# A change to a kernel

A Trainium2 kernel in raw Bass. Each change is traced through the code before it is run; then its result is given, and at the end why.

## The inputs

From the reference program:

~~~python
kernel_name = 'mk_flamingo_gated_d2_seqx_r4_91c05a'
~~~

The reference program's inputs, by name, type and shape:

~~~text
x: float32 [16, 256, 256]
ctx_1024: float32 [16, 256, 256]
g_xattn: float32 [2]
g_ffn: float32 [2]
L0_xattn_W_q: float32 [256, 1024]
L0_xattn_W_k: float32 [256, 64]
L0_xattn_W_v: float32 [256, 64]
L0_xattn_W_o: float32 [1024, 256]
L0_ffn_U1: float32 [256, 64]
L0_ffn_V1: float32 [64, 1024]
L0_ffn_b1: float32 [1024]
L0_ffn_U2: float32 [1024, 64]
L0_ffn_V2: float32 [64, 256]
L0_ffn_b2: float32 [256]
L1_xattn_Wq: float32 [256, 256]
L1_xattn_bq: float32 [256]
L1_xattn_Wk: float32 [256, 256]
L1_xattn_bk: float32 [256]
L1_xattn_Wv: float32 [256, 256]
L1_xattn_bv: float32 [256]
L1_ffn_w_gate: float32 [1024, 256]
L1_ffn_w_up: float32 [1024, 256]
L1_ffn_w_down: float32 [256, 1024]
~~~

## The kernel

This version passes the check below. Parts that the changes do not touch are left out, as marked.

~~~python
from contextlib import ExitStack
import concourse.bass as bass
from concourse import mybir
F32 = mybir.dt.float32
F32R = mybir.dt.float32r
BF16 = mybir.dt.bfloat16
ALU = mybir.AluOpType
ACT = mybir.ActivationFunctionType
AXX = mybir.AxisListType.X
P = 128
LN_EPS = 1e-5
CLIP = 1e-5
# ... lines 13 to 15 left out
def nth(n):
    return n + CREDIT
def flamingo(nc, x, ctx, g_xattn, g_ffn, Wq0, Wk0, Wv0, Wo0, U1, V1, b1, U2, V2, b2,
             Wq1, bq1, Wk1, bk1, Wv1, bv1, Wg, Wu, Wd, out):
    NB, SEQ, D = x.shape
    DK = Wk0.shape[1]
    PAIRS = Wq0.shape[1] // (2 * DK)
    FF = V1.shape[1]
    TB = SEQ // P
    KD = D // P
    KF = FF // P
    NT = NB * TB
    assert (SEQ, D, DK, PAIRS) == (256, 256, 64, 8) and NB % 2 == 0
    with ExitStack() as whole:
        def sb(name, shape, dt=F32, scope=whole):
            return scope.enter_context(nc.sbuf_tensor(name, shape, dt))
        def sem(name):
            return whole.enter_context(nc.semaphore(name))
        bank = [whole.enter_context(nc.psum_tensor(f"bank{i}", [P, 512], F32)) for i in range(8)]
        x_all = sb("x_all", [P, NT, D])
        ident = sb("ident", [P, P])
# ... lines 37 to 40 left out
        pool_goes, dve_goes, sp_goes = sem("pool_goes"), sem("dve_goes"), sem("sp_goes")
        def counted(name):
            s = sem(name)
            credits.append(s)
            return s
        const_done, const_mask = sem("const_done"), sem("const_mask")
        gates_in, gates_done = sem("gates_in"), sem("gates_done")
        w_in = [sem(f"w_in{i}") for i in range(4)]
        w_high, w_low = sem("w_high"), sem("w_low")
        def split_weights(block, parts, high_sem, low_sem, high0, low0, extra_sync=None, extra_act=None):
            @block.sync
            def _(sp):
                for loads, raw, high, low, landed in parts:
                    for dst, src in loads:
                        sp.dma_start(dst, src).then_inc(landed, 16)
                if extra_sync:
                    extra_sync(sp)
            @block.scalar
            def _(act):
                if extra_act:
                    extra_act(act)
                for loads, raw, high, low, landed in parts:
                    act.wait_ge(landed, 16 * len(loads))
                    act.activation(high, raw, ACT.Copy).then_inc(high_sem, 1)
            @block.vector
            def _(dve):
                for i, (loads, raw, high, low, landed) in enumerate(parts):
                    dve.wait_ge(high_sem, high0 + i + 1)
                    dve.tensor_tensor(low, raw, high.bitcast(F32), ALU.subtract).then_inc(low_sem, 1)
# ... lines 70 to 103 stand in the diff
                act.wait_ge(gates_in, 32)
                act.activation(gates[:, :], gates[:, :], ACT.Tanh).then_inc(gates_done, 1)
            @block.gpsimd
            def _(pool):
                pool.memset(ident[:, :], 0.0).then_inc(const_done, 1)
                pool.memset(mask[:, :], 0.0).then_inc(const_done, 1)
                pool.memset(half[:, :], -0.5).then_inc(const_done, 1)
                pool.wait_ge(const_done, 3)
                pool.affine_select(out=ident[:, :], in_=ident[:, :], compare_op=ALU.not_equal, fill=1.0,
                                   base=0, pattern=[[-1, P]], channel_multiplier=1).then_inc(const_done, 1)
                pool.affine_select(out=mask[:, P:2 * P], in_=mask[:, P:2 * P], compare_op=ALU.is_ge, fill=MASKED,
                                   base=0, pattern=[[-1, P]], channel_multiplier=1).then_inc(const_done, 1)
                pool.wait_ge(const_done, 5)
                pool.tensor_copy(ident16[:, :], ident[:, :]).then_inc(const_mask, 1)
# ... lines 118 to 128 stand in the diff
        stats6 = sb("stats6", [P, TB, 6], F32, p1)
        meanvar = sb("meanvar", [P, TB, 2], F32, p1)
        vare = sb("vare", [P, TB], F32, p1)
        rstd = sb("rstd", [P, TB], F32, p1)
# ... lines 133 to 138 stand in the diff
        rowsum = sb("rowsum", [P, 8, TB], F32, p1)
        rowinv = sb("rowinv", [P, 8, TB], F32, p1)
        BLK = 3 * P
        probs = sb("probs", [P, 8, BLK], F32, p1)
        probsT = sb("probsT", [P, 2, 2, BLK], F32, p1)
        oH, oL = (sb(n, [P, 2, SEQ], F32R, p1) for n in ("oH", "oL"))
        q_bank, s_bank, pT_bank, o_bank, wo_bank, prep_bank = (
            bank[0], bank[1:3], bank[3:5], bank[5], bank[6], bank[7])
        NPAIR = NB * PAIRS
        def there(b0, p):
            return not isinstance(b0, int) or 0 <= b0 * PAIRS + p < NPAIR
        def loop(eng, step):
            for r in range(-5, 1):
                step(0, r)
            with eng.Fori(0, NB // 2 - 1) as it:
                for r in range(1, 2 * PAIRS + 1):
                    step(it * 2, r)
            for r in range(1, 2 * PAIRS + 1):
# ... lines 157 to 166 stand in the diff
                def load(b, par):
                    if not isinstance(b, int) or b >= 2:
                        sp.wait_ge(stats_done, nth(b - 1))
                        sp.wait_ge(cT_mm, nth(b - 1))
                    sp.dma_start(x_all[:, bass.ds(b * TB, TB), :],
                                 x[bass.ds(b, 1), :, :].rearrange("a (t p) d -> p (a t) d", p=P)).then_inc(x_in[par], 16)
                    sp.dma_start(ctx_sb[:, par, :, :],
                                 ctx[bass.ds(b, 1), :, :].rearrange("a (t p) d -> p (a t) d", p=P)).then_inc(ctx_in[par], 16)
                load(0, 0)
                load(1, 1)
                with sp.Fori(1, NB // 2) as it:
# ... lines 178 to 180 left out
            def _(pool):
                def root(b):
                    pool.wait_ge(stats_done, nth(b + 1))
                    pool.sem_inc(pool_goes, 1)
                    pool.tensor_scalar(vare[:, :], meanvar[:, :, 1], LN_EPS, 1.0, ALU.add, ALU.mult).then_inc(var_eps, 1)
                    pool.wait_ge(var_eps, nth(b + 1))
                    pool.tensor_tensor(rstd[:, :], vare[:, :], half[:, 0:TB], ALU.pow).then_inc(rstd_done, 1)
                def normalise(b0, p, h):
                    r = (2 * p + h) % 8
                    pool.wait_ge(inv_done, nth(b0 * PAIRS + p + 1))
                    pool.sem_inc(pool_goes, 1)
                    pool.tensor_scalar(probs[:, r, 0:P], probs[:, r, 0:P], rowinv[:, r, 0:1], 1.0, ALU.mult, ALU.mult)
# ... lines 193 to 203 stand in the diff
            @block.scalar
            def _(act):
                def xT(b, par):
                    act.wait_ge(xT_mm, nth(b + 1))
                    act.activation(xTH[:, par, :, :], prep_bank[:, :].rearrange("p (k n) -> p k n", k=KD), ACT.Copy).then_inc(xT_high, 1)
                def cT(b):
                    act.wait_ge(cT_mm, nth(b + 1))
# ... lines 211 to 218 stand in the diff
                        rows = slice(h * DK, h * DK + DK)
                        act.activation(q_st[rows, p % 2, h, :], q_bank[rows, 0:SEQ], ACT.Copy,
                                       scale=DK ** -0.5).then_inc(q_high, 1)
                def exp(b0, p, h):
                    g = (b0 * PAIRS + p) * 2 + h
                    r = (2 * p + h) % 8
                    act.wait_ge(max_done, nth(g + 1))
                    act.activation(probs[:, r, 0:P], probs[:, r, 0:P], ACT.Exp, bias=negmax[:, r, 0:1], scale=-1.0,
                                   accum_out=rowsum[:, r, 0:1])
                    act.activation(probs[:, r, P:BLK], probs[:, r, P:BLK], ACT.Exp, bias=negmax[:, r, 1:2], scale=-1.0,
                                   accum_out=rowsum[:, r, 1:2]).then_inc(exp_done, 1)
                def pT(b0, p):
                    act.wait_ge(pT_mm, nth((b0 * PAIRS + p) * 2 + 2))
                    act.activation(probsT[:, p % 2, 1, :], pT_bank[1][:, 0:BLK], ACT.Copy).then_inc(pT_odd, 1)
                def o(b0, p):
# ... lines 234 to 242 stand in the diff
                    if there(b0, r + 5):
# ... lines 244 to 258 stand in the diff
                def stats(b, par):
                    dve.wait_ge(x_in[par], 16 * (b // 2 + 1) if isinstance(b, int) else (b - par) * 8 + 16)
                    dve.wait_ge(xn_done, nth(b))
                    for t in range(TB):
                        dve.bn_stats(stats6[:, t, :], x_all[:, b * TB + t, :])
                    dve.drain()
                    for t in range(TB):
                        i = dve.bn_aggr(meanvar[:, t, :], stats6[:, t, :])
                    i.then_inc(stats_done, 1)
                def layernorm(b):
                    dve.wait_ge(rstd_done, nth(b + 1))
                    dve.wait_ge(xT_mm, nth(b))
                    for t in range(TB):
                        i = dve.tensor_scalar(xn[:, t, :], x_all[:, b * TB + t, :], meanvar[:, t, 0:1], rstd[:, t:t + 1],
                                              ALU.subtract, ALU.mult)
                    i.then_inc(xn_done, 1)
                def low(sem_high, n, dst, src, high, sem_low):
                    dve.wait_ge(sem_high, nth(n))
                    dve.tensor_tensor(dst, src, high.bitcast(F32), ALU.subtract).then_inc(sem_low, 1)
                def xT(b, par):
                    low(xT_high, b + 1, xTL[:, par, :, :], prep_bank[:, :].rearrange("p (k n) -> p k n", k=KD),
                        xTH[:, par, :, :], xT_low)
                def cT(b):
# ... lines 282 to 288 stand in the diff
                        dve.wait_ge(q_high, nth((b0 * PAIRS + p) * 2 + h + 1))
                        dve.scalar_tensor_tensor(out=q_st[other, p % 2, h, :], in0=q_bank[rows, 0:SEQ], scalar=DK ** -0.5,
                                                 in1=q_st[rows, p % 2, h, :].bitcast(F32), op0=ALU.mult,
                                                 op1=ALU.subtract).then_inc(q_low, 1)
                def rowmax(b0, p, h):
                    r = (2 * p + h) % 8
                    u = b0 * PAIRS + p
                    dve.wait_ge(s_mm, nth(u * 2 + h + 1))
                    dve.wait_ge(pT_mm, nth((u - 4) * 2 + h + 1))
# ... lines 298 to 300 left out
                    dve.tensor_tensor_reduce(probs[:, r, P:BLK], s_bank[h][:, SEQ:2 * SEQ], mask[:, :], -1.0, -MASKED * 10,
# ... lines 302 to 306 left out
                def pT(b0, p):
                    dve.wait_ge(pT_mm, nth((b0 * PAIRS + p) * 2 + 1))
                    dve.tensor_copy(probsT[:, p % 2, 0, :], pT_bank[0][:, 0:BLK]).then_inc(pT_even, 1)
                def o(b0, p):
                    low(o_high, b0 * PAIRS + p + 1, oL[:, p % 2, :], o_bank[:, 0:SEQ], oH[:, p % 2, :], o_low)
                def residual(b):
                    dve.wait_ge(wo_mm, nth((b + 1) * PAIRS))
                    dve.scalar_tensor_tensor(out=x_all[:, bass.ds(b * TB, TB), :].rearrange("p t d -> p (t d)"),
                                             in0=wo_bank[:, :], scalar=gates[:, 0:1],
# ... lines 316 to 325 stand in the diff
                    if r % PAIRS == 0 and (not isinstance(b, int) or b >= 1):
# ... lines 327 to 350 stand in the diff
            def _(pe):
                def turn(src, k):
                    for t in range(TB):
                        i = pe.transpose(prep_bank[:, k * SEQ + t * P:k * SEQ + (t + 1) * P], src[:, t, k * P:(k + 1) * P], ident[:, :])
# ... lines 355 to 386 stand in the diff
                    if j == 0:
                        pe.wait_ge(xT_low, nth(b + 1))
                    pe.wait_ge(q_low, nth(2 * u))
                    cols = slice(j * P, (j + 1) * P)
                    n = 0
                    for k in range(KD):
                        for w, c in ((WqH, xTH), (WqL, xTH), (WqH, xTL)):
                            i = pe.matmul(q_bank[:, 0:SEQ], w[:, k, cols], c[:, par, k, :], start=(n == 0), stop=(n == 3 * KD - 1))
                            n += 1
                    i.then_inc(q_mm, 1)
                def scores(b0, p, h):
                    u = b0 * PAIRS + p
                    b, par, j = batch_of(b0, p)
                    if j == 0 and h == 0:
                        pe.wait_ge(kv_low, nth(b + 1))
                    pe.wait_ge(q_low, nth(2 * u + h + 1))
                    pe.wait_ge(max_done, nth(2 * u + h - 1))
                    for t in range(TB):
                        ps = s_bank[h][:, t * SEQ:(t + 1) * SEQ]
                        qt = q_st[:, p % 2, h, t * P:(t + 1) * P]
                        pe.matmul(ps, qt, kH[:, par, :], start=True, stop=False)
                        i = pe.matmul(ps, qt, kL[:, par, :], start=False, stop=True)
                    i.then_inc(s_mm, 1)
                def pT(b0, p, h):
                    u = b0 * PAIRS + p
                    pe.wait_ge(norm_done, nth(2 * u + h + 1))
                    pe.wait_ge((pT_even, pT_odd)[h], nth(u))
                    r = (2 * p + h) % 8
                    for n, c in enumerate((0, P, 2 * P)):
                        i = pe.transpose(pT_bank[h][:, n * P:(n + 1) * P], probs[:, r, c:c + P], ident[:, :])
                    i.then_inc(pT_mm, 1)
                def values(b0, p):
                    u = b0 * PAIRS + p
                    b, par, j = batch_of(b0, p)
# ... lines 421 to 426 stand in the diff
                                          probsT[:, p % 2, h, t * SEQ:t * SEQ + SEQ - t * P], start=(t == 0), stop=(t == 1))
                    i.then_inc(pv_mm, 1)
                def project(b0, p):
                    u = b0 * PAIRS + p
                    b, par, j = batch_of(b0, p)
                    pe.wait_ge(o_low, nth(u + 1))
                    if j == 0:
                        pe.wait_ge(x_done, nth(b))
                    n = 0
                    for t in range(TB):
                        for o, w in ((oH, WoH), (oH, WoL), (oL, WoH)):
                            i = pe.matmul(wo_bank[:, t * D:(t + 1) * D], o[:, p % 2, t * P:(t + 1) * P], w[:, j, :],
                                          start=(j == 0 and n == 0), stop=(j == PAIRS - 1), skip_group_check=True)
# ... lines 440 to 446 stand in the diff
                        scores(b0, r + 4, 0)
                    if there(b0, r + 2):
                        pT(b0, r + 2, 0)
                    if there(b0, r + 4):
                        scores(b0, r + 4, 1)
                    if there(b0, r + 2):
                        pT(b0, r + 2, 1)
                    if there(b0, r + 1):
# ... lines 455 to 469 stand in the diff
        CH = 512
        CT = CH // P
        NC = NT // CT
        p2 = ExitStack()
        U1H, U1L = (sb(n, [P, KD, 2 * R], F32R, p2) for n in ("U1H", "U1L"))
        V1H, V1L = (sb(n, [P, FF], F32R, p2) for n in ("V1H", "V1L"))
        V2H, V2L = (sb(n, [P, D], F32R, p2) for n in ("V2H", "V2L"))
        U2s = sb("U2s", [P, KF, R], F32, p2)
        b1T = sb("b1T", [P, KF], F32, p2)
        gb2 = sb("gb2", [P, D], F32, p2)
        raw = ExitStack()
        U1R = sb("U1R", [P, KD, 2 * R], F32, raw)
        V1R = sb("V1R", [P, FF], F32, raw)
        V2R = sb("V2R", [P, D], F32, raw)
        credits.clear()
        n_stats, n_eps, n_rstd, n_xn, n_bias = (counted(n) for n in ("n_stats", "n_eps", "n_rstd", "n_xn", "n_bias"))
        f_xT, f_xTH, f_xTL = counted("f_xT"), counted("f_xTH"), counted("f_xTL")
        f_p, f_pH, f_pL = counted("f_p"), counted("f_pH"), counted("f_pL")
        f_h, f_gelu, f_q, f_qH, f_qL = (counted(n) for n in ("f_h", "f_gelu", "f_q", "f_qH", "f_qL"))
        f_v, f_res = counted("f_v"), counted("f_res")
        second_credits = list(credits)
        w2_in = [sem(f"w2_in{i}") for i in range(4)]
        b2_scaled = sem("b2_scaled")
        with nc.Block() as block:
            def more_loads(sp):
                sp.dma_start(U2s[:, :, :], U2.rearrange("(j p) r -> p j r", p=P)).then_inc(w2_in[3], 16)
                sp.dma_start(b1T[:, :], b1.rearrange("(j p) -> p j", p=P), allow_slow_non_contiguous=True).then_inc(w2_in[3], 16)
                sp.dma_start(gb2[:, :], b2.partition_broadcast(P)).then_inc(w2_in[3], 16)
            @block.gpsimd
            def _(pool):
# ... lines 500 to 503 left out
            split_weights(block, [
                ([(U1R[:, :, 0:R], wq_view(U1)), (U1R[:, :, R:2 * R], wq_view(U1))],
# ... lines 506 to 508 left out
            ], w_high, w_low, 3, 3, more_loads)
        raw.close()
# ... lines 511 to 530 left out
        def inside(c0, k, n):
            return not isinstance(c0, int) or 0 <= c0 + k < n
        with nc.Block() as block:
            @block.gpsimd
            def _(pool):
# ... lines 536 to 550 left out
            def _(dve):
                def stats(c):
                    dve.wait_ge(n_xn, nth(c))
                    for t in range(CT):
                        dve.bn_stats(fst6[:, t, :], x_all[:, c * CT + t, :])
                    dve.drain()
                    for t in range(CT):
                        i = dve.bn_aggr(fmv[:, t, :], fst6[:, t, :])
                    i.then_inc(n_stats, 1)
                def layernorm(c):
                    dve.wait_ge(n_rstd, nth(c + 1))
                    dve.wait_ge(f_xT, nth(c))
                    for t in range(CT):
                        i = dve.tensor_scalar(fxn[:, t, :], x_all[:, c * CT + t, :], fmv[:, t, 0:1], frs[:, t:t + 1],
                                              ALU.subtract, ALU.mult)
                    i.then_inc(n_xn, 1)
                def step(c0, k):
                    if inside(c0, k - 1, NC):
                        c = c0 + k - 1
                        dve.wait_ge(f_qH, nth(c + 1))
                        dve.tensor_tensor(fqL[:, :], qq_bank[:, :], fqH[:, :].bitcast(F32), ALU.subtract).then_inc(f_qL, 1)
                    if inside(c0, k + 1, NC):
                        layernorm(c0 + k + 1)
# ... lines 574 to 581 left out
                    if inside(c0, k + 2, NC):
                        stats(c0 + k + 2)
                    if inside(c0, k + 1, NC):
                        c = c0 + k + 1
                        for j in range(KD):
                            dve.wait_ge(f_xTH, nth(KD * c + j + 1))
                            dve.tensor_tensor(fxL[:, j, :], x_bank[j][:, :], fxH[:, j, :].bitcast(F32), ALU.subtract).then_inc(f_xTL, 1)
                        dve.wait_ge(f_pH, nth(c + 1))
                        dve.tensor_tensor(fps[R:2 * R, (k + 1) % 2, :], p_bank[R:2 * R, :], fps[R:2 * R, (k + 1) % 2, :].bitcast(F32),
                                          ALU.subtract).then_inc(f_pL, 1)
                loop2(dve, step)
            @block.scalar
            def _(act):
# ... lines 595 to 597 left out
                def step(c0, k):
                    if inside(c0, k - 1, NC):
                        act.wait_ge(f_q, nth(c0 + k))
                        act.activation(fqH[:, :], qq_bank[:, :], ACT.Copy).then_inc(f_qH, 1)
                    for f in range(KF):
                        if inside(c0, k, NC):
                            gelu(c0 + k, f)
                        if f == 5 and inside(c0, k + 1, NC):
                            for j in range(KD):
                                act.wait_ge(f_xT, nth(c0 + k + 2))
                                act.activation(fxH[:, j, :], x_bank[j][:, :], ACT.Copy).then_inc(f_xTH, 1)
                    if inside(c0, k + 1, NC):
                        act.wait_ge(f_p, nth(c0 + k + 2))
                        act.activation(fps[:, (k + 1) % 2, :], p_bank[:, :], ACT.Copy).then_inc(f_pH, 1)
                loop2(act, step)
            @block.tensor
            def _(pe):
                def turn(c):
                    pe.wait_ge(n_xn, nth(c + 1))
                    pe.wait_ge(f_xTL, nth(KD * c))
                    for j in range(KD):
                        for t in range(CT):
                            i = pe.transpose(x_bank[j][:, t * P:(t + 1) * P], fxn[:, t, j * P:(j + 1) * P], ident[:, :])
# ... lines 621 to 630 left out
                def up1(c, par, f):
# ... lines 632 to 634 left out
                    cols = slice(f * P, (f + 1) * P)
                    pe.matmul(h_bank[f % 2][:, :], V1H[:, cols], fps[:, par, :], start=True, stop=False)
                    pe.matmul(h_bank[f % 2][:, :], V1L[:, cols], fps[:, par, :], start=False, stop=True).then_inc(f_h, 1)
                def down2(c, f):
# ... lines 639 to 641 left out
                    for g in (f, f + 1):
                        rows = slice((g % 2) * R, (g % 2) * R + R)
                        i = pe.matmul(qq_bank[rows, :], U2s[:, g, :], fh[:, g % 4, :], start=(g < 2), stop=(g >= KF - 2))
                    if f == KF - 2:
                        i.then_inc(f_q, 1)
                def up2(c):
                    pe.wait_ge(f_qL, nth(c + 1))
                    for j in range(2):
                        pe.wait_ge(f_res, nth(2 * (c - 1) + j + 1))
                        for t in range(2):
                            cols = slice((2 * j + t) * P, (2 * j + t + 1) * P)
# ... lines 653 to 677 left out
        raw = ExitStack()
        w3R = [sb(n, [P, KD, D], F32, raw) for n in ("wq3R", "wk3R", "wv3R")]
        credits.clear()
        m_stats, m_eps, m_rstd, m_xn = (counted(n) for n in ("m_stats", "m_eps", "m_rstd", "m_xn"))
        a_xT, a_xTH, a_xTL, a_cT, a_cTH, a_cTL = (counted(n) for n in ("a_xT", "a_xTH", "a_xTL", "a_cT", "a_cTH", "a_cTL"))
        a_k, a_kH, a_kL, a_q, a_qH, a_qL, a_v, a_vb = (counted(n) for n in ("a_k", "a_kH", "a_kL", "a_q", "a_qH", "a_qL", "a_v", "a_vb"))
        a_s, a_max, a_bias, a_exp, a_inv, a_pT, a_pTs, a_o, a_res = (counted(n) for n in (
            "a_s", "a_max", "a_bias", "a_exp", "a_inv", "a_pT", "a_pTs", "a_o", "a_res"))
        third_credits = list(credits)
        w3_in = [sem(f"w3_in{i}") for i in range(4)]
        c_in = [sem("c_in0"), sem("c_in1")]
        with nc.Block() as block:
            def more_loads(sp):
                sp.dma_start(bqT[:, :], bq1.rearrange("(j p) -> p j", p=P), allow_slow_non_contiguous=True).then_inc(w3_in[3], 16)
                sp.dma_start(bkT[:, :], bk1.rearrange("(j p) -> p j", p=P), allow_slow_non_contiguous=True).then_inc(w3_in[3], 16)
                sp.dma_start(bvB[:, :], bv1.partition_broadcast(P)).then_inc(w3_in[3], 16)
                sp.wait_ge(w3_in[3], 48)
            @block.gpsimd
            def _(pool):
                for s in third_credits:
                    pool.sem_inc(s, CREDIT)
            split_weights(block, [
                ([(w3R[i][:, :, :], wq_view(w))], w3R[i][:, :, :], w3[i][0][:, :, :], w3[i][1][:, :, :], w3_in[i])
                for i, w in enumerate((Wq1, Wk1, Wv1))], w_high, w_low, 6, 6, more_loads)
        raw.close()
# ... lines 703 to 709 left out
        axH, axL, acH, acL = (sb(n, [P, 2, KD, SEQ], F32R, p3) for n in ("axH", "axL", "acH", "acL"))
        akH, akL, aqH, aqL = (sb(n, [P, KD, SEQ], F32R, p3) for n in ("akH", "akL", "aqH", "aqL"))
# ... lines 712 to 716 left out
        ap_ = sb("ap", [P, TB, SEQ], F32, p3)
        apT = sb("apT", [P, TB, SEQ], F32, p3)
        xT_b, cT_b, k_b, q_b, v_b, s_b, pT_b, o_b = bank
        def loop3(eng, step):
            for k in range(-3, 0):
                step(0, k)
            with eng.Fori(0, (NB - 4) // 2) as it:
                for k in range(2):
                    step(it * 2, k)
            for k in range(4):
                step(NB - 4, k)
        def halves(t):
            return t[:, :].rearrange("p (k n) -> p k n", k=2)
        with nc.Block() as block:
            @block.sync
            def _(sp):
                def load(b, par):
                    sp.wait_ge(a_cT, nth(b - 1))
                    sp.dma_start(ctx3[:, par, :, :],
                                 ctx[bass.ds(b, 1), :, :].rearrange("a (t p) d -> p (a t) d", p=P)).then_inc(c_in[par], 16)
                with sp.Fori(0, NB // 2) as it:
# ... lines 738 to 740 left out
            def _(pool):
                def step(b0, k):
                    if inside(b0, k + 3, NB):
# ... lines 744 to 751 left out
            def _(act):
                def step(b0, k):
                    b, par = b0 + k, k % 2
                    if inside(b0, k + 2, NB):
                        act.wait_ge(a_xT, nth(b + 3))
                        act.activation(axH[:, par, :, :], halves(xT_b), ACT.Copy).then_inc(a_xTH, 1)
                        act.wait_ge(a_cT, nth(b + 3))
                        act.activation(acH[:, par, :, :], halves(cT_b), ACT.Copy).then_inc(a_cTH, 1)
                    if inside(b0, k + 1, NB):
                        act.wait_ge(a_k, nth(b + 2))
                        for m in range(KD):
                            act.activation(akH[:, m, :], k_b[:, m * SEQ:(m + 1) * SEQ], ACT.Identity, bias=bkT[:, m:m + 1]).then_inc(a_kH, 1)
                    if inside(b0, k, NB):
                        act.wait_ge(a_pT, nth(b + 1))
                        act.activation(apT[:, :, :], halves(pT_b), ACT.Copy).then_inc(a_pTs, 1)
                    if inside(b0, k + 1, NB):
                        act.wait_ge(a_q, nth(b + 2))
                        for m in range(KD):
                            act.activation(aqH[:, m, :], q_b[:, m * SEQ:(m + 1) * SEQ], ACT.Identity, bias=bqT[:, m:m + 1]).then_inc(a_qH, 1)
                        act.wait_ge(a_bias, nth(b + 2))
                        for t in range(TB):
                            act.activation(ap_[:, t, :], s_b[:, t * SEQ:(t + 1) * SEQ], ACT.Exp, bias=abias[:, t:t + 1],
# ... lines 774 to 776 left out
            def _(dve):
                def low(dst, src, high, done):
                    dve.tensor_tensor(dst, src, high.bitcast(F32), ALU.subtract).then_inc(done, 1)
                def low_biased(n, sem_high, dst, src, bias, high, done):
                    for m in range(KD):
                        dve.wait_ge(sem_high, nth(n + KD))
                        dve.scalar_tensor_tensor(out=dst[:, m, :], in0=src[:, m * SEQ:(m + 1) * SEQ], scalar=bias[:, m:m + 1],
                                                 in1=high[:, m, :].bitcast(F32), op0=ALU.add, op1=ALU.subtract).then_inc(done, 1)
                def step(b0, k):
                    b, par = b0 + k, k % 2
                    if inside(b0, k + 3, NB):
# ... lines 788 to 794 left out
                    if inside(b0, k + 2, NB):
                        dve.wait_ge(a_xTH, nth(b + 3))
                        low(axL[:, par, :, :], halves(xT_b), axH[:, par, :, :], a_xTL)
                        dve.wait_ge(a_cTH, nth(b + 3))
                        low(acL[:, par, :, :], halves(cT_b), acH[:, par, :, :], a_cTL)
                    if inside(b0, k + 1, NB):
                        low_biased(KD * (b + 1), a_kH, akL, k_b, bkT, akH, a_kL)
                        low_biased(KD * (b + 1), a_qH, aqL, q_b, bqT, aqH, a_qL)
                    if inside(b0, k, NB):
# ... lines 804 to 809 left out
                    if inside(b0, k + 1, NB):
                        dve.wait_ge(a_v, nth(b + 2))
                        dve.tensor_tensor(av[:, :, :], halves(v_b), bvB[:, :].unsqueeze(1).to_broadcast([P, TB, D]), ALU.add).then_inc(a_vb, 1)
                    if inside(b0, k + 3, NB):
                        dve.wait_ge(m_rstd, nth(b + 4))
                        dve.wait_ge(a_xT, nth(b + 3))
                        for t in range(TB):
                            i = dve.tensor_scalar(mxn[:, t, :], x_all[:, (b + 3) * TB + t, :], mmv[:, t, 0:1], mrs[:, t:t + 1],
                                                  ALU.subtract, ALU.mult)
                        i.then_inc(m_xn, 1)
                    if inside(b0, k + 1, NB):
# ... lines 821 to 832 left out
            def _(pe):
                def turn(dst, src):
                    for j in range(KD):
                        for t in range(TB):
                            i = pe.transpose(dst[:, j * SEQ + t * P:j * SEQ + (t + 1) * P], src[:, t, j * P:(j + 1) * P], ident[:, :])
                    return i
                def rows(dst, w, aH, aL, done):
                    for m in range(KD):
                        n = 0
                        for j in range(KD):
                            for wp, a in ((w[0], aH), (w[1], aH), (w[0], aL)):
                                i = pe.matmul(dst[:, m * SEQ:(m + 1) * SEQ], wp[:, j, m * P:(m + 1) * P], a[:, j, :],
# ... lines 845 to 847 left out
                def by_token(dst, aH, aL, wH, wL, done):
                    for t in range(TB):
                        n = 0
                        for j in range(KD):
                            for a, w in ((aH, wH), (aH, wL), (aL, wH)):
                                i = pe.matmul(dst[:, t * SEQ:(t + 1) * SEQ], a[:, j, t * P:(t + 1) * P], w[:, j, :],
# ... lines 854 to 856 left out
                def step(b0, k):
                    b, par = b0 + k, k % 2
                    nxt = 1 - par
                    if inside(b0, k + 2, NB):
# ... lines 861 to 863 left out
                        pe.wait_ge(c_in[par], 16 * ((b + 2) // 2 + 1) if isinstance(b, int) else (b0 + 2 + k - par) * 8 + 16)
                        pe.wait_ge(a_cTL, nth(b + 2))
                        turn(cT_b, ctx3[:, par, :, :]).then_inc(a_cT, 1)
                    if inside(b0, k + 1, NB):
                        pe.wait_ge(a_cTL, nth(b + 2))
                        pe.wait_ge(a_kL, nth(KD * (b + 1)))
                        rows(k_b, w3[1], acH[:, nxt, :, :], acL[:, nxt, :, :], a_k)
                    if inside(b0, k, NB):
                        pe.wait_ge(a_exp, nth(TB * (b + 1)))
                        pe.wait_ge(a_pTs, nth(b))
                        for j in range(TB):
                            for t in range(TB):
                                i = pe.transpose(pT_b[:, j * SEQ + t * P:j * SEQ + (t + 1) * P], ap_[:, t, j * P:(j + 1) * P], ident[:, :])
                        i.then_inc(a_pT, 1)
                    if inside(b0, k + 1, NB):
                        pe.wait_ge(a_xTL, nth(b + 2))
                        pe.wait_ge(a_qL, nth(KD * (b + 1)))
                        rows(q_b, w3[0], axH[:, nxt, :, :], axL[:, nxt, :, :], a_q)
                    if inside(b0, k, NB):
# ... lines 883 to 890 left out
                    if inside(b0, k + 1, NB):
# ... lines 892 to 905 left out
        raw = ExitStack()
        w4R = [sb(n, [P, 2048], F32, raw) for n in ("wgR", "wuR", "wdR")]
        w4T = [sb(n, [P, 2048], BF16, raw) for n in ("wgQ", "wuQ", "wdQ")]
        part = sb("part", [P, 3], F32, raw)
        wscale = sb("wscale", [P, 3], F32, raw)
        ones = sb("ones", [P, P], F32, raw)
        w4_in = [sem(f"w4_in{i}") for i in range(3)]
        t_part, t_tot, t_mean, t_quant, t_turn, t_ones = (sem(n) for n in ("t_part", "t_tot", "t_mean", "t_quant", "t_turn", "t_ones"))
        credits.clear()
        z_stats, z_eps, z_rstd, z_xn, z_max, z_dq, z_qa, z_qb = (counted(n) for n in (
            "z_stats", "z_eps", "z_rstd", "z_xn", "z_max", "z_dq", "z_qa", "z_qb"))
        z_dq0, z_h2, z_nm, z_rd = (counted(n) for n in ("z_dq0", "z_h2", "z_nm", "z_rd"))
        z_xT, z_xTs, z_g, z_u, z_silu, z_h, z_hmax, z_hdq = (counted(n) for n in (
            "z_xT", "z_xTs", "z_g", "z_u", "z_silu", "z_h", "z_hmax", "z_hdq"))
        z_ha, z_hb, z_hT, z_hTs, z_d, z_res = (counted(n) for n in ("z_ha", "z_hb", "z_hT", "z_hTs", "z_d", "z_res"))
        fourth_credits = list(credits)
        with nc.Block() as block:
            @block.sync
            def _(sp):
                for i, w in enumerate((Wg, Wu, Wd)):
                    sp.dma_start(w4R[i][:, :].rearrange("p (j n) -> p j n", n=w.shape[1]),
                                 w.rearrange("(j p) n -> p j n", p=P)).then_inc(w4_in[i], 16)
            @block.gpsimd
            def _(pool):
# ... lines 930 to 934 left out
            def _(dve):
# ... lines 936 to 951 left out
            def _(pe):
# ... lines 953 to 964 left out
            def _(act):
                for i, dst in enumerate((WgT, WuT, WdT)):
                    act.wait_ge(t_turn, i + 1)
                    flat = dst[:, :, :].rearrange("p a b -> p (a b)")
                    for n in range(2):
                        act.activation(flat[:, n * 1024:(n + 1) * 1024], bank[2 * i + n][:, :].bitcast(BF16), ACT.Copy)
        raw.close()
# ... lines 972 to 985 left out
        stored = [sem("stored0"), sem("stored1")]
# ... lines 987 to 995 left out
        with nc.Block() as block:
            @block.gpsimd
            def _(pool):
# ... lines 999 to 1023 left out
            def _(act):
                def step(i0, k):
# ... lines 1026 to 1040 left out
                    if inside(i0, k - 1, NT):
                        act.wait_ge(z_hT, nth(i))
                        act.wait_ge(z_d, nth(i - 1))
                        act.activation(zhT[:, :, :], hT_bank[:, :].bitcast(BF16).rearrange("p (k n) -> p k n", k=KF), ACT.Copy).then_inc(z_hTs, 1)
                loop4(act, step)
            @block.vector
            def _(dve):
# ... lines 1048 to 1102 left out
            def _(pe):
# ... lines 1104 to 1136 left out
            def _(sp):
                out_v = out.rearrange("b (t p) d -> p (b t) d", p=P)
                def store(b, half_, before):
                    sp.wait_ge(z_res, nth(TB * (b + 1)))
                    sp.sem_inc(sp_goes, 1)
                    if before is not None:
                        sp.wait_ge(stored[half_], before)
                    sp.dma_start(out_v[:, bass.ds(b * TB, TB), :], x_all[:, bass.ds(b * TB, TB), :]).then_inc(stored[half_], 16)
                store(0, 0, None)
                store(1, 1, None)
                with sp.Fori(1, NB // 2) as it:
                    store(it * 2, 0, it * 16)
                    store(it * 2 + 1, 1, it * 16)
                sp.wait_ge(stored[0], 16 * (NB // 2))
                sp.wait_ge(stored[1], 16 * (NB // 2))
# ... lines 1152 to 1171 left out
~~~

## The check

Each version is built for the chip and then run in the instruction-level simulator with its race detector on. The run must end, and the outputs must be finite and agree with the reference within bounds. A version can fail by a data race, a semaphore race, a deadlock, NaN or inf, wrong values, a read of memory that it has not written, or a refusal by the build. The simulator fills memory that was never written with NaN and refuses most reads of bytes that still belong to an earlier tile.

## Change 1, to the kernel above

~~~diff
--- before.py
+++ after.py
@@ -70,34 +70,29 @@
         p1 = ExitStack()
         WqH, WqL = (sb(n, [P, KD, 2 * DK * PAIRS], F32R, p1) for n in ("WqH", "WqL"))
         WoH, WoL = (sb(n, [P, PAIRS, D], F32R, p1) for n in ("WoH", "WoL"))
-        WkH, WkL = (sb(n, [P, KD, 2 * DK], F32R, p1) for n in ("WkH", "WkL"))
-        Wv = sb("Wv", [P, KD, DK], F32, p1)
+        WkvH, WkvL = (sb(n, [P, KD, 2 * DK], F32R, p1) for n in ("WkvH", "WkvL"))
         mask = sb("mask", [P, 2 * P], F32, p1)
         raw = ExitStack()
         WqR = sb("WqR", [P, KD, 2 * DK * PAIRS], F32, raw)
         WoR = sb("WoR", [P, PAIRS, D], F32, raw)
-        WkR = sb("WkR", [P, KD, 2 * DK], F32, raw)
+        WkvR = sb("WkvR", [P, KD, 2 * DK], F32, raw)
         x_in = [sem("x_in0"), sem("x_in1")]
         ctx_in = [sem("ctx_in0"), sem("ctx_in1")]
         stats_done, var_eps, rstd_done, xn_done = (counted(n) for n in (
             "stats_done", "var_eps", "rstd_done", "xn_done"))
         xT_mm, xT_high, xT_low = counted("xT_mm"), counted("xT_high"), counted("xT_low")
         cT_mm, cT_high, cT_low = counted("cT_mm"), counted("cT_high"), counted("cT_low")
-        kv_mm, kv_high, kv_low = counted("kv_mm"), counted("kv_high"), counted("kv_low")
+        kv_mm, kv_high, kv_low, v_mm, v_done = (counted(n) for n in ("kv_mm", "kv_high", "kv_low", "v_mm", "v_done"))
         q_mm, q_high, q_low = counted("q_mm"), counted("q_high"), counted("q_low")
         s_mm, max_done, exp_done, inv_done, norm_done = (counted(n) for n in (
             "s_mm", "max_done", "exp_done", "inv_done", "norm_done"))
         pT_mm, pT_even, pT_odd = counted("pT_mm"), counted("pT_even"), counted("pT_odd")
         pv_mm, o_high, o_low = counted("pv_mm"), counted("o_high"), counted("o_low")
         wo_mm, x_done = counted("wo_mm"), counted("x_done")
-        wv_in = sem("wv_in")
         first_credits = list(credits)
         def wq_view(w):
             return w.rearrange("(k p) n -> p k n", p=P)
         with nc.Block() as block:
-            def more_loads(sp):
-                sp.dma_start(Wv[:, :, :], wq_view(Wv0)).then_inc(wv_in, 16)
-                sp.wait_ge(wv_in, 16)
             def tanh_gates(act):
                 act.dma_start(gates[:, 0:2], g_xattn.partition_broadcast(P)).then_inc(gates_in, 16)
                 act.dma_start(gates[:, 2:4], g_ffn.partition_broadcast(P)).then_inc(gates_in, 16)
@@ -118,11 +113,11 @@
                 for s in first_credits:
                     pool.sem_inc(s, CREDIT)
             split_weights(block, [
-                ([(WkR[:, :, 0:DK], wq_view(Wk0)), (WkR[:, :, DK:2 * DK], wq_view(Wk0))],
-                 WkR[:, :, :], WkH[:, :, :], WkL[:, :, :], w_in[0]),
+                ([(WkvR[:, :, 0:DK], wq_view(Wk0)), (WkvR[:, :, DK:2 * DK], wq_view(Wv0))],
+                 WkvR[:, :, :], WkvH[:, :, :], WkvL[:, :, :], w_in[0]),
                 ([(WqR[:, :, :], wq_view(Wq0))], WqR[:, :, :], WqH[:, :, :], WqL[:, :, :], w_in[1]),
                 ([(WoR[:, :, :], wq_view(Wo0))], WoR[:, :, :], WoH[:, :, :], WoL[:, :, :], w_in[2]),
-            ], w_high, w_low, 0, 0, more_loads, tanh_gates)
+            ], w_high, w_low, 0, 0, None, tanh_gates)
         raw.close()
         ctx_sb = sb("ctx_sb", [P, 2, TB, D], F32, p1)
         xn = sb("xn", [P, TB, D], F32, p1)
@@ -133,6 +128,7 @@
         xTH, xTL = (sb(n, [P, 2, KD, SEQ], F32R, p1) for n in ("xTH", "xTL"))
         cTH, cTL = (sb(n, [P, KD, SEQ], F32R, p1) for n in ("cTH", "cTL"))
         kH, kL = (sb(n, [P, 2, SEQ], F32R, p1) for n in ("kH", "kL"))
+        vT_sb = sb("vT_sb", [P, SEQ], F32, p1)
         v_sb = sb("v_sb", [P, 2, TB * DK], F32, p1)
         q_st = sb("q_st", [P, 2, 2, SEQ], F32R, p1)
         negmax = sb("negmax", [P, 8, TB], F32, p1)
@@ -157,10 +153,9 @@
                 step(NB - 2, r)
         def batch_of(b0, p):
             return b0 + p // PAIRS, (p // PAIRS) % 2, p % PAIRS
-        def next_batch(b0, p):
-            b, par, j = batch_of(b0, p)
-            ok = not isinstance(b, int) or b + 1 < NB
-            return b + 1, 1 - par, ok and there(b0, p)
+        def ahead(b0, r, n):
+            b, par, _ = batch_of(b0, r)
+            return b + n, (par + n) % 2, not isinstance(b, int) or 0 < b + n < NB
         with nc.Block() as block:
             @block.sync
             def _(sp):
@@ -193,11 +188,11 @@
                     pool.tensor_scalar(probs[:, r, P:BLK], probs[:, r, P:BLK], rowinv[:, r, 1:2], 1.0,
                                        ALU.mult, ALU.mult).then_inc(norm_done, 1)
                 def step(b0, r):
-                    nb, _, ok = next_batch(b0, r)
                     if there(b0, r + 3):
                         normalise(b0, r + 3, 0)
                         normalise(b0, r + 3, 1)
-                    if r % PAIRS == 0 and ok:
+                    nb, _, ok = ahead(b0, r, 2)
+                    if r % PAIRS == 4 and ok:
                         root(nb)
                 root(0)
                 loop(pool, step)
@@ -211,8 +206,13 @@
                     act.activation(cTH[:, :, :], prep_bank[:, :].rearrange("p (k n) -> p k n", k=KD), ACT.Copy).then_inc(cT_high, 1)
                 def kv(b, par):
                     act.wait_ge(kv_mm, nth(b + 1))
-                    act.activation(kH[:, par, :], prep_bank[:, 0:SEQ], ACT.Copy)
-                    act.activation(v_sb[:, par, :], prep_bank[:, SEQ:SEQ + TB * DK], ACT.Copy).then_inc(kv_high, 1)
+                    for h in range(2):
+                        act.activation(kH[h * DK:(h + 1) * DK, par, :], prep_bank[0:DK, 0:SEQ], ACT.Copy)
+                    act.wait_ge(v_mm, nth(b))
+                    act.activation(vT_sb[DK:P, :], prep_bank[DK:P, 0:SEQ], ACT.Copy).then_inc(kv_high, 1)
+                def v(b, par):
+                    act.wait_ge(v_mm, nth(b + 1))
+                    act.activation(v_sb[:, par, :], prep_bank[:, SEQ:SEQ + TB * DK], ACT.Copy).then_inc(v_done, 1)
                 def q(b0, p):
                     act.wait_ge(q_mm, nth(b0 * PAIRS + p + 1))
                     for h in range(2):
@@ -234,9 +234,17 @@
                     act.wait_ge(pv_mm, nth(b0 * PAIRS + p + 1))
                     act.activation(oH[:, p % 2, :], o_bank[:, 0:SEQ], ACT.Copy).then_inc(o_high, 1)
                 def step(b0, r):
-                    nb, npar, ok = next_batch(b0, r)
+                    nb, npar, ok = ahead(b0, r, 1)
                     if there(b0, r):
                         o(b0, r)
+                    if ok and r % PAIRS == 1:
+                        cT(nb)
+                    if ok and r % PAIRS == 2:
+                        xT(nb, npar)
+                    if ok and r % PAIRS == 3:
+                        kv(nb, npar)
+                    if ok and r % PAIRS == 4:
+                        v(nb, npar)
                     if there(b0, r + 3):
                         exp(b0, r + 3, 0)
                         exp(b0, r + 3, 1)
@@ -244,15 +252,10 @@
                         q(b0, r + 5)
                     if there(b0, r + 2):
                         pT(b0, r + 2)
-                    if ok and r % PAIRS == 1:
-                        xT(nb, npar)
-                    if ok and r % PAIRS == 2:
-                        cT(nb)
-                    if ok and r % PAIRS == 3:
-                        kv(nb, npar)
+                cT(0)
                 xT(0, 0)
-                cT(0)
                 kv(0, 0)
+                v(0, 0)
                 loop(act, step)
             @block.vector
             def _(dve):
@@ -282,7 +285,11 @@
                     low(cT_high, b + 1, cTL[:, :, :], prep_bank[:, :].rearrange("p (k n) -> p k n", k=KD),
                         cTH[:, :, :], cT_low)
                 def kv(b, par):
-                    low(kv_high, b + 1, kL[:, par, :], prep_bank[:, 0:SEQ], kH[:, par, :], kv_low)
+                    dve.wait_ge(kv_high, nth(b + 1))
+                    for h in range(2):
+                        rows = slice(h * DK, h * DK + DK)
+                        i = dve.tensor_tensor(kL[rows, par, :], prep_bank[0:DK, 0:SEQ], kH[0:DK, par, :].bitcast(F32), ALU.subtract)
+                    i.then_inc(kv_low, 1)
                 def q(b0, p):
                     for h in range(2):
                         rows, other = slice(h * DK, h * DK + DK), slice((1 - h) * DK, (1 - h) * DK + DK)
@@ -316,10 +323,17 @@
                                              in1=x_all[:, bass.ds(b * TB, TB), :].rearrange("p t d -> p (t d)"),
                                              op0=ALU.mult, op1=ALU.add).then_inc(x_done, 1)
                 def step(b0, r):
-                    nb, npar, ok = next_batch(b0, r)
+                    nb, npar, ok = ahead(b0, r, 1)
+                    second, spar, some = ahead(b0, r, 2)
                     b = b0 + r // PAIRS
                     if there(b0, r):
                         o(b0, r)
+                    if ok and r % PAIRS == 1:
+                        cT(nb)
+                    if ok and r % PAIRS == 2:
+                        xT(nb, npar)
+                    if ok and r % PAIRS == 3:
+                        kv(nb, npar)
                     if there(b0, r + 4):
                         rowmax(b0, r + 4, 0)
                         rowmax(b0, r + 4, 1)
@@ -327,24 +341,18 @@
                         residual(b - 1)
                     if there(b0, r + 3):
                         inverse(b0, r + 3)
-                    if ok and r % PAIRS == 1:
-                        layernorm(nb)
+                    if some and r % PAIRS == 6:
+                        layernorm(second)
                     if there(b0, r + 5):
                         q(b0, r + 5)
                     if there(b0, r + 2):
                         pT(b0, r + 2)
-                    if ok and r % PAIRS == 0:
-                        stats(nb, npar)
-                    if ok and r % PAIRS == 1:
-                        xT(nb, npar)
-                    if ok and r % PAIRS == 2:
-                        cT(nb)
-                    if ok and r % PAIRS == 3:
-                        kv(nb, npar)
+                    if some and r % PAIRS == 4:
+                        stats(second, spar)
                 stats(0, 0)
                 layernorm(0)
+                cT(0)
                 xT(0, 0)
-                cT(0)
                 kv(0, 0)
                 loop(dve, step)
             @block.tensor
@@ -355,32 +363,31 @@
                     return i
                 def xT(b):
                     pe.wait_ge(xn_done, nth(b + 1))
-                    pe.wait_ge(kv_low, nth(b))
+                    pe.wait_ge(cT_low, nth(b + 1))
                     for k in range(KD):
                         i = turn(xn, k)
                     i.then_inc(xT_mm, 1)
                 def cT(b, par):
                     pe.wait_ge(ctx_in[par], 16 * (b // 2 + 1) if isinstance(b, int) else (b - par) * 8 + 16)
-                    pe.wait_ge(xT_low, nth(b + 1))
+                    pe.wait_ge(v_done, nth(b))
                     for k in range(KD):
                         i = turn(ctx_sb[:, par, :, :], k)
                     i.then_inc(cT_mm, 1)
                 def kv(b):
                     pe.wait_ge(cT_low, nth(b + 1))
+                    pe.wait_ge(xT_low, nth(b + 1))
                     n = 0
                     for k in range(KD):
-                        for w, c in ((WkH, cTH), (WkL, cTH), (WkH, cTL)):
-                            pe.matmul(prep_bank[:, 0:SEQ], w[:, k, :], c[:, k, :], start=(n == 0), stop=(n == 3 * KD - 1))
+                        for w, c in ((WkvH, cTH), (WkvL, cTH), (WkvH, cTL)):
+                            i = pe.matmul(prep_bank[:, 0:SEQ], w[:, k, :], c[:, k, :], start=(n == 0), stop=(n == 3 * KD - 1))
                             n += 1
+                    i.then_inc(kv_mm, 1)
+                def v(b):
+                    pe.wait_ge(kv_low, nth(b + 1))
                     for t in range(TB):
-                        n = 0
-                        for k in range(KD):
-                            for c in (cTH, cTL):
-                                i = pe.matmul(prep_bank[:, SEQ + t * DK:SEQ + (t + 1) * DK],
-                                              c[:, k, t * P:(t + 1) * P].bitcast(F32), Wv[:, k, :],
-                                              start=(n == 0), stop=(n == 2 * KD - 1))
-                                n += 1
-                    i.then_inc(kv_mm, 1)
+                        i = pe.matmul(prep_bank[:, SEQ + t * DK:SEQ + (t + 1) * DK], vT_sb[DK:P, t * P:(t + 1) * P],
+                                      ident[DK:P, DK:P], start=True, stop=True)
+                    i.then_inc(v_mm, 1)
                 def q(b0, p):
                     u = b0 * PAIRS + p
                     b, par, j = batch_of(b0, p)
@@ -421,6 +428,8 @@
                     pe.wait_ge(pT_even, nth(u + 1))
                     pe.wait_ge(pT_odd, nth(u + 1))
                     pe.wait_ge(o_low, nth(u))
+                    if j == 0:
+                        pe.wait_ge(v_done, nth(b + 1))
                     for t in range(TB):
                         for h in range(2):
                             i = pe.matmul(o_bank[h * DK:(h + 1) * DK, t * P:SEQ], v_sb[:, par, t * DK:(t + 1) * DK],
@@ -440,7 +449,7 @@
                             n += 1
                     i.then_inc(wo_mm, 1)
                 def step(b0, r):
-                    nb, npar, ok = next_batch(b0, r)
+                    nb, npar, ok = ahead(b0, r, 1)
                     if there(b0, r + 5):
                         q(b0, r + 5)
                     if there(b0, r + 4):
@@ -455,15 +464,18 @@
                         values(b0, r + 1)
                     if there(b0, r):
                         project(b0, r)
+                    if ok and r % PAIRS == 0:
+                        cT(nb, npar)
                     if ok and r % PAIRS == 1:
                         xT(nb)
                     if ok and r % PAIRS == 2:
-                        cT(nb, npar)
+                        kv(nb)
                     if ok and r % PAIRS == 3:
-                        kv(nb)
+                        v(nb)
+                cT(0, 0)
                 xT(0)
-                cT(0, 0)
                 kv(0)
+                v(0)
                 loop(pe, step)
         p1.close()
         R = U1.shape[1]
~~~

### Trace

1. The diff, hunk by hunk.
- Hunk 1: `WkH/WkL/Wv` become `WkvH/WkvL`; new counted semaphores `v_mm`, `v_done`; `wv_in` and `more_loads` go.
- Hunk 2: `WkvR` columns 0:64 hold Wk0, columns 64:128 hold Wv0.
- Hunk 3: new `vT_sb` [128, 256] F32.
- Hunk 4: `next_batch` is replaced by `ahead(b0, r, n)`, with ok = `0 < b + n < NB`.
- Hunk 5: Pool `root` runs for batch+2 at `r % 8 == 4`.
- Hunks 6 to 8: ACT `kv` copies `prep_bank[0:64]` into both halves of `kH` and `prep_bank[64:128]` into `vT_sb`; new `v`; new order.
- Hunks 9 to 11: DVE `kv` writes `kL` in halves; `stats` and `layernorm` move to batch+2 at r%8 = 4 and 6.
- Hunks 12 to 14: PE `xT`, `cT`, `kv` waits change; new `v` matmul into `prep_bank[:, 256:384]`; `values` waits on `v_done`; new order cT, xT, kv, v.

2. Is every batch still prepared? `loop` runs r = -5..0 at b0=0, then r = 1..16 per pair of batches.
- `ahead(0,-4,2)`: -4//8 = -1, so batch 1, par (1+2)%2 = 1, and -4%8 = 4. `stats(1,1)` and `root(1)` run at r=-4, `layernorm(1)` at r=-2.
- `ahead(0,-5,1)` gives batch 0 and ok false, so batch 0 is not repeated.
- PE `cT(1)` runs at r=0, `xT(1)` at r=1, `kv` at 2, `v` at 3.
- In the loop, r=4 gives stats(b0+2), r=12 gives b0+3, r=8 gives cT(b0+2), r=16 gives cT(b0+3).
- At b0=NB-2 these are all at least NB and are dropped; r=1..3 prepare NB-1. Each batch appears once.

3. Do the loads arrive? `load(b)` waits `stats_done` and `cT_mm` at nth(b-1), meaning batch b-2 is done. `stats(2)` at r=4 needs load(2), which needs stats(0) and cT(0), both in the prologue. `stats(3)` at r=12 needs cT(1) from r=0. `ctx_sb[:, par]` is overwritten only after cT(b-2) has read it. The `x_in` count in the loop for second=b0+3, par 1, is (b0+2)*8+16 = 16*((b0+3)//2+1), which is correct.

4. Deadlock in the stats chain? In Pool's step, `normalise(r+3)` precedes `root`, which waits on `stats_done` posted at the end of DVE's same step. DVE's step r needs `pT_mm` for r+2, which needs `norm_done` of r+2 from Pool's step r-1. No cycle forms. `layernorm(b)` waits `xT_mm` nth(b): layernorm(1) at r=-2 needs xT(0) from the prologue, and layernorm(2) at r=6 needs xT(1) from r=1. `xn`, `meanvar` and `rstd` stay guarded by `xn_done` nth(b) and that wait.

5. `prep_bank`, one user at a time?
- cT(b) waits `v_done` nth(b), ACT's last read of batch b-1. DVE's kv(b-1) reads lie behind `kv_low`, then `v_mm`, then `v_done`.
- xT waits `cT_low`; kv waits `xT_low`; v waits `kv_low`, which follows `kv_high`.
- ACT's `vT_sb` copy reads partitions 64:128 and posts `kv_high`; DVE starts after it.
- The chain is serial, so no two engines meet in the bank.
- `cTH/cTL` are rewritten after `cT_mm`(b+1), which follows `v_done`(b) and so `kv_mm`(b).
- `xTH[par]` for b+2 is written at r=10 after `xT_mm`. The last `q` of batch b is at r+5=7, r=2, earlier in PE order, and the Trainium skill, "PSUM — Partial Sum Buffer", states that matmuls complete in program order.

6. Is `kH` complete when DVE reads it? The two `kH` copies carry no increment; `kv_high` sits on the third activation. The same page calls the ScalarE queue strict FIFO, which is an issue order. The three write disjoint bytes, and the old code also signalled `kH` through the following activation. This is a small residual risk. `vT_sb` is rewritten behind `act.wait_ge(v_mm, nth(b))`, and only rows 64:128 are written and read.

7. Is `v_sb` ordered? `values` at j=0 waits `v_done` nth(b+1). For batch 1, v runs at PE r=3 and ACT r=4, and values(8) at r=7. The write of `v_sb[par]` for batch 2 follows `v_mm` at PE r=11; the last values of batch 0 is at r=6. Both directions are covered. `scores` of batch 1 begins at r+4=8, r=4, waiting `kv_low`, which DVE posts early in step 3 after ACT's kv in step 3 and PE's kv at the end of step 2. `q(8)` at PE r=3 waits `xT_low`, posted in DVE step 2, ahead of the rowmax work. ACT's xT(1) in step 2 needs PE's end of step 1 only. Every new wait points to an earlier step.

8. Can a cumulative wait be skipped past? Each new increment for batch b+1 depends on the consumer of batch b having passed its wait: `v_mm`(b+1) follows cT(b+1), which waits `v_done`(b). `v_done`(2) is posted at ACT r=12, after `v_mm`(2), which follows PE's values(8) wait. `stats_done` runs ahead of SP's wait by a batch: load(3) waits nth(2), while stats(2) needs only load(2). In the old code stats(2) had the same dependence, and the increments come from one engine. `cT_mm` is alike. Both new semaphores are made before `first_credits`, so they receive CREDIT.

9. Values. lhsT `Wkv[:, k, :]` gives output partitions 0:64 = K^T and 64:128 = V^T over 256 tokens. `kH` holds K^T in both halves as before. `kL[rows]` = K − `kH[0:64]`, and both halves of `kH` are equal. `v`: lhsT `vT_sb[64:128, t*128:(t+1)*128]` is [64,128], rhs `ident[64:128, 64:128]` is a 64×64 identity, and the output [128, 64] is V for token tile t at columns 256+64t. Each matmul has start=True, stop=True, so clearing the bank's bits leaves the t=0 data intact.

10. Legality. Both `v` operands start at partition 64 and are F32; the output starts at partition 0. The Trainium skill, "TensorE: Matmul & The Clock Gate", allows a row position of 64 that matches the operands' start. Both t matmuls use the same row tile. DVE `kv` has one PSUM input and one SBUF input, both starting at partition 0, with output at 64 for h=1, the same shift that `q` makes into `q_st[other]`. ACT's copy from partitions 0:64 to 64:128 is a new shift for that engine; the Trainium skill does not say whether ScalarE may do this. Space grows by 1 KiB for `vT_sb` and shrinks by 512 B for `Wv`. The removed `wv_in` wait guarded only `Wv`; Wv0 now lands under `w_in[0]` at 32.

11. Weighing. No certain fault appears. The riskiest new access is PE's `cT(b)` overwriting `prep_bank`, closed by `pe.wait_ge(v_done, nth(b))`. What remains open is the partition-shifted ACT copy (a possible build refusal) and the unsignalled `kH` copies. The version is expected to pass.

Verdict before the run: it passes the check (chance of passing: 80 in 100).

### Result

The version passed the check.

## Why change 1 passed

A near version failed with a data race:

~~~text
PsumBankConflict: PSUM bank conflict (core 0): PE WRITE(bank7) and the earlier DVE READ(bank7) both use PSUM bank 7, partitions 0-31, and nothing orders them: the earlier instruction is DVE instruction #13 and engine PE is only synchronized with DVE instructions through #11.
Prior Instruction I-1189 : DVE TensorTensor out=[dt.float32r@kL_set+32768:[[512, 64], [1, 256]]] in=[dt.float32@bank7_set:[[512, 64], [1, 256]], dt.float32@kH_set:[[512, 64], [1, 256]]] op=AluOpType.subtract  update:S[kv_low]++1
[cut]
~~~

From that version to this one:

~~~diff
--- before.py
+++ after.py
@@ -384,5 +384,5 @@
                     i.then_inc(kv_mm, 1)
                 def v(b):
-                    pe.wait_ge(kv_high, nth(b + 1))
+                    pe.wait_ge(kv_low, nth(b + 1))
                     for t in range(TB):
                         i = pe.matmul(prep_bank[:, SEQ + t * DK:SEQ + (t + 1) * DK], vT_sb[DK:P, t * P:(t + 1) * P],
~~~

The most fragile place is `prep_bank` (bank7) between `kv` and the new `v`. After `kv_mm`, ScalarE copies K and V out and posts `kv_high`. VectorE then reads `prep_bank[0:DK, 0:SEQ]` twice to form `kL` and posts `kv_low` on the second read. PE's `v` writes `prep_bank[:, SEQ + t * DK:SEQ + (t + 1) * DK]`: columns 256 to 383, on all 128 partitions. The columns are disjoint from VectorE's 0 to 255, but bank and partitions 0 to 63 are shared. The Trainium skill, "PSUM — Partial Sum Buffer", states that two engines on one bank and quadrant collide even at different addresses.

`pe.wait_ge(kv_low, nth(b + 1))` in `v` keeps them apart. It also covers `vT_sb`, since VectorE waits on `kv_high` first.

The near version waited on `kv_high`. That orders only ScalarE's copies, so PE's write and VectorE's reads were released by the same increment. The message names this pair: PE WRITE(bank7) against I-1189, the VectorE subtract into `kL` that reads bank7 and updates `kv_low`, with PE synchronized through #11 while the read is #13. The PE instruction is cut from the message; it is likely the matmul in `v`, the only place that differs. Message and skill page agree.

The trace in hindsight. Step 5 decided it: it followed bank7 user by user and noted that "v waits `kv_low`, which follows `kv_high`". Two statements in it are false, and neither bears on the verdict. Step 7 ends with "Every new wait points to an earlier step", but PE's `xT` waits on `cT_low`, `kv` on `xT_low` and `v` on `kv_low`, which VectorE posts in the same step; no cycle forms because VectorE posts them early in that step. Step 1 gives PE hunks 12 to 14, but the diff has four PE hunks, 12 to 15. Step 11 ranked `cT(b)` as the riskiest access; the near run points at the wait in `v`. The pass settles two doubts for build and simulator only: the ScalarE copy from partitions 0:64 to 64:128 is accepted, and the two `kH` copies signalled through the third activation raise no race. On the chip both are not run. Step 4 leaned on Pool's `root` and VectorE's `inverse` and `rowmax`, of which `rowmax` is printed only in part and the body of `inverse` not at all; step 8 took the crediting from the loop over `first_credits`.

To carry over. When a change adds a matmul into a PSUM bank that ScalarE and then VectorE evacuate, check that it waits on the semaphore of the last reader of that bank and quadrant, not only on the producer of its own operand; disjoint columns do not separate the engines.
